# A change to a kernel

A Trainium2 kernel in raw Bass. Each change is traced through the code before it is run; then its result is given, and at the end why.

## The inputs

From the reference program:

~~~python
kernel_name = 'mk_gnn_resnorm_d1_gnn_r8_8d9e11'
_drawn_inputs = setup_inputs
def setup_inputs(seed: int=0):
    np.random.seed(seed)
    _w = jnp.asarray
    def _rec_inputs():
        import jax
        import jax.numpy as jnp
        _gk = jax.random.key(seed)
        x = -0.000202 + 1 * jax.random.normal(jax.random.fold_in(_gk, 1), (6250, 256), jnp.float32)
        src = jax.random.randint(jax.random.fold_in(_gk, 2), (200000,), 0, 6250, jnp.int32)
        dst = jax.random.randint(jax.random.fold_in(_gk, 3), (200000,), 0, 6250, jnp.int32)
        _o = jnp.argsort(dst, stable=True)
        src = src[_o]
        dst = dst[_o]
        return (x, src, dst)
    x, src, dst = _rec_inputs()
    def _L0_gnn_setup():
        import jax, jax.numpy as jnp
        import numpy as np
        N_NODES = 3125
        N_EDGES = 50000
        D = 256
        key = jax.random.key(seed)
        k1, k2, k3, k4, k5 = jax.random.split(key, 5)
        feat = jax.random.normal(k1, (N_NODES, D), dtype=jnp.float32)
        src = jax.random.randint(k2, (N_EDGES,), 0, N_NODES, dtype=jnp.int32)
        dst = jax.random.randint(k3, (N_EDGES,), 0, N_NODES, dtype=jnp.int32)
        a = float(np.sqrt(6.0 / (D + D)))
        W1 = jax.random.uniform(k4, (D, D), minval=-a, maxval=a, dtype=jnp.float32)
        W2 = jax.random.uniform(k5, (D, D), minval=-a, maxval=a, dtype=jnp.float32)
        b = jnp.zeros((D,), dtype=jnp.float32)
        return {'feat': feat, 'W1': W1, 'W2': W2, 'b': b, 'src': src, 'dst': dst}
    _L0_gnn_all = _L0_gnn_setup()
    _L0_gnn_in = {k: v for k, v in _L0_gnn_all.items() if k in ('W1', 'W2', 'b')}
    del _L0_gnn_all
    return {'x': x, 'src': src, 'dst': dst, 'L0_gnn_W1': _L0_gnn_in['W1'], 'L0_gnn_W2': _L0_gnn_in['W2'], 'L0_gnn_b': _L0_gnn_in['b']}
def setup_inputs(seed=0):
    import zlib
    import numpy as np
    out = dict(_drawn_inputs(seed))
    spreads = {'L0_gnn_b': (0.0, 0.8)}
    factors = {'L0_gnn_W2': 5.306}
    for name, (base, spread) in spreads.items():
        noise = np.random.default_rng([zlib.crc32(name.encode()), seed]).standard_normal(out[name].shape)
        drawn = base * np.exp(spread * noise) if base else spread * noise
        out[name] = jnp.asarray(drawn.astype(out[name].dtype))
    for name, factor in factors.items():
        out[name] = (out[name] * factor).astype(out[name].dtype)
    return out
~~~

## The kernel

This version passes the check below. Parts that the changes do not touch are left out, as marked.

~~~python
from contextlib import ExitStack
import concourse.bass as bass
from concourse import mybir
F32 = mybir.dt.float32
BF16 = mybir.dt.bfloat16
I32 = mybir.dt.int32
U16 = mybir.dt.uint16
F16 = mybir.dt.float16
ALU = mybir.AluOpType
ACT = mybir.ActivationFunctionType
AX_X = mybir.AxisListType.X
P = 128
TILES = 8
RING = 4
QUARTERS = 4
W = 48
NEAR = 4
LAG = 2
LEAD = 2
GATHER_BLOCKS = 23
LIST_N = 4
LIST_T = 2
LISTS_W = 2
KEY_RING = 4
EROW = 64
PAD_ID = 8191
PARTS = 3
X_CHUNKS = 7
HT = 16
UNROLL = 20
FIRST_TURNS = 2
HI_RING = 4
STEP_LEAD = 8
SIGN_GROUPS = (4, 9, 14, 19)
HIGH_ON_ACT = (1, 3, 4, 6)
LOW_ON_DVE = ()
SPAN = 7
BATCH = 4
SLOTS = 8
def build(nc, x, src, dst, w1, w2, bias, out):
    N, D = x.shape
    E = src.shape[0]
    H = D // P
    BLOCKS = -(-N // P)
    BG = GATHER_BLOCKS
    BD = BLOCKS - BG
    ROWS_LAST = N - (BLOCKS - 1) * P
    HIST_GROUPS = -(-E // (P * HT * UNROLL)) * UNROLL
    GROUPS = BG * QUARTERS + 1
    TC = -(-HIST_GROUPS * HT // P)
    TT = TC * P
    GT = -(-(GROUPS + 1) // QUARTERS) * QUARTERS * TILES
    FULL_CHUNKS = E // (P * P)
    REST_ROWS, REST_EDGES = divmod(E - FULL_CHUNKS * P * P, P)
    BC = BLOCKS // X_CHUNKS
    WN = LISTS_W * LIST_N
    WT = LISTS_W * LIST_T
    WB = P // WN
    WQ = WB // QUARTERS
    SETS = -(-BD * WB * LISTS_W // P)
    WE = LIST_T * P
    WROWS = WE // EROW
    ND0 = BG * P
    LKEYS = LIST_N * BLOCKS
    KEYS = LISTS_W * LKEYS
    TAB = SETS * P * LIST_T
    assert TAB >= (BD * WB + 2 * WQ) * WT and SETS * LIST_N < P and E % EROW == 0
    ROW_CHUNKS = TC * P // EROW
    SET_N = P * LIST_N
    assert SET_N & (SET_N - 1) == 0
    TAKEN = GROUPS * TILES + SETS * WE + GROUPS
    y_dram = nc.dram_tensor("y_parts", [BLOCKS * P, PARTS * D], BF16, kind="Internal").ap()
    ctx = ExitStack()
    with ctx:
        def sb(name, shape, dt):
            return ctx.enter_context(nc.sbuf_tensor(name, shape, dt))
        def sem(name):
            return ctx.enter_context(nc.semaphore(name))
# ... lines 79 to 110 left out
        with ph1:
            def sb1(name, shape, dt):
                return ph1.enter_context(nc.sbuf_tensor(name, shape, dt))
# ... lines 114 to 141 left out
            WWORDS = 2 * SETS * WE
# ... lines 143 to 145 left out
            free = words[:, 3 * WWORDS:].bitcast(F32)
            in_group = free[:, 0:GROUPS * TILES]
            in_window = free[:, GROUPS * TILES:GROUPS * TILES + SETS * WE]
            half_lo = words[:, -TT:].bitcast(F32)
            lo_step = words[:, -TT - HT * P:-TT].bitcast(BF16).rearrange("p (k t n) -> p k t n", k=2, t=HT)
            taken = free[:, GROUPS * TILES + SETS * WE:].bitcast(BF16)[:, 0:TAKEN]
            in_reach = words[0:1, -TT - HT * P - 3 * P:].bitcast(F32)[:, 0:GROUPS]
            assert GROUPS <= P and 3 * WWORDS + GROUPS * TILES + SETS * WE + TAKEN // 2 + 1 <= (
                BLOCKS * (PARTS * D + 2) // 2 - TT - HT * P - 3 * P)
            differ = words[:, -TT - HT * P - P:-TT - HT * P].bitcast(F32)
# ... lines 156 to 164 left out
            def ps1(name, shape):
                return ph1.enter_context(nc.psum_tensor(name, shape, F32))
# ... lines 167 to 172 left out
            total_ps = base_ps
            batches = [(s, c, min(4, TC - c)) for s in (1, 0) for c in range(0, TC, 4)]
            DST_BATCHES = len(batches) // 2
            assert UNROLL % HI_RING == 0 and (UNROLL - len(SIGN_GROUPS)) % 2 == 0 and len(SIGN_GROUPS) % 2 == 0
            assert SIGN_GROUPS[0] >= STEP_LEAD - HI_RING and all(b >= a + STEP_LEAD for a, b in
                                                                 zip(SIGN_GROUPS, SIGN_GROUPS[2:] + tuple(q + UNROLL for q in SIGN_GROUPS)))
            with nc.Block() as block:
                @block.sync
                def _(sp):
# ... lines 182 to 201 left out
                    for c in range(X_CHUNKS):
                        if c + 1 in LOW_ON_DVE:
                            sp.wait_ge(s_lo_dve, sum(i <= c + 1 for i in LOW_ON_DVE))
                        else:
                            sp.wait_ge(s_lo3, sum(i + 1 not in LOW_ON_DVE for i in range(c + 1)))
                        sp.dma_start(y_dram[c * BC * P:(c + 1) * BC * P, :].rearrange("(c p) d -> p c d", p=P),
                                     yp_1[:, c * BC:(c + 1) * BC, 0:PARTS * D]
# ... lines 209 to 211 left out
                def _(pool):
# ... lines 213 to 221 left out
                    nc.gpsimd.iota(thr_i[:, :], pattern=[[SET_N, SETS]], base=ND0, channel_multiplier=LIST_N)
                    nc.gpsimd.iota(held_i[0:1, :], pattern=[[P, GT // TILES // QUARTERS], [0, QUARTERS]], base=-LAG * P,
                                   channel_multiplier=0)
                    nc.gpsimd.iota(iota_i[:, :], pattern=[[1, LKEYS]], base=0, channel_multiplier=0)
# ... lines 226 to 245 left out
                    GE = GROUPS * TILES
                    m = [0]
                    def link(ins):
                        m[0] += 1
                        ins.then_inc(s_mask, 1)
                        pool.wait_ge(s_mask, m[0])
                    def within(mask, values, low, high):
                        link(nc.gpsimd.tensor_scalar(mask, values, low, high, ALU.max, ALU.min))
                        link(nc.gpsimd.tensor_tensor(mask, mask, values, ALU.subtract))
                        link(nc.gpsimd.tensor_scalar(mask, mask, 0.0, None, ALU.is_equal))
                    pool.wait_ge(s_near1, 1)
                    within(in_reach[:, :], near[0:1, 0:GROUPS], float(P), float(NEAR * P))
                    pool.wait_ge(s_rel, 1)
                    within(in_group[:, :], rel[:, 0:GE], 0.0, float(W - 1))
# ... lines 260 to 267 left out
                    for c in range(X_CHUNKS):
                        if c + 1 not in LOW_ON_DVE:
                            pool.wait_ge(s_mid, c + 1)
                            b = slice(c * BC, (c + 1) * BC)
# ... lines 272 to 274 left out
                def _(dve):
                    n = [0]
                    def link(ins):
                        n[0] += 1
                        ins.then_inc(s_setup, 1)
                        dve.wait_ge(s_setup, n[0])
# ... lines 281 to 301 left out
                    SHARE = ROW_CHUNKS // 2
# ... lines 303 to 319 left out
                    def factor_hots(j, q):
                        g = j * UNROLL + q
                        for k, n, hots in ((1, BLOCKS, hi_hot1), (0, P, lo_hot1)):
                            if k == 0 and q in SIGN_GROUPS:
                                continue
                            dve.wait_ge(s_hist, g + (1 if k == 1 else HI_RING - 1))
                            half = q % HI_RING if k == 1 else sum(i not in SIGN_GROUPS for i in range(q)) % 2
                            last = nc.vector.tensor_tensor(hots[:, half, :, :], iota_x[:, 0:n, :],
                                                           lohi[:, k, bass.ds(g * HT, HT)].unsqueeze(1)
                                                           .to_broadcast([P, n, HT]), ALU.is_equal)
                        last.then_inc(s_hot1, 1)
                    with nc.vector.Fori(0, FIRST_TURNS) as j:
                        for q in range(UNROLL):
                            factor_hots(j, q)
                    nc.vector.tensor_scalar(idx_tab[:, :], srcT[:, 0:GT], float(N - 1), None, ALU.min)
                    dve.wait_ge(s_basep, 1)
                    link(nc.vector.tensor_tensor(near[0:1, :], base_ps[0:1, 0:GT // TILES], held[0:1, :], ALU.subtract))
                    nc.vector.sem_inc(s_near1, 1)
                    nc.vector.tensor_scalar(base_i[0:1, :], near[0:1, :], 0.0, float(NEAR * P), ALU.max, ALU.min)
                    nc.vector.tensor_tensor(rel[:, :].rearrange("p (g t) -> p g t", t=TILES),
                                            dstT[:, 0:GT].rearrange("p (g t) -> p g t", t=TILES),
# ... lines 341 to 345 left out
                    for s in range(SETS):
                        last = nc.vector.tensor_scalar(wkey[:, 0, s, :], wedge[:, 1, s, :], thr[:, s:s + 1],
                                                       float(LIST_N), ALU.subtract, ALU.min)
                    link(last)
                    link(nc.vector.tensor_scalar(wkey[:, 0, :, :], wkey[:, 0, :, :], -1.0, float(BLOCKS),
# ... lines 351 to 358 left out
                    link(nc.vector.reduce_sum(total[0:1, :], total_ps[0:1, :], axis=AX_X))
                    nc.vector.tensor_scalar(general[0:1, :], total[0:1, :], float(E + GROUPS), None,
                                            ALU.not_equal).then_inc(s_flag, 1)
                    dve.wait_ge(s_histall, 1)
# ... lines 363 to 371 left out
                    for c in range(X_CHUNKS):
                        if c not in HIGH_ON_ACT:
                            for b in range(c * BC, (c + 1) * BC):
                                last = nc.vector.tensor_scalar(yp[:, b, 0, :], xs[:, b, :], rs[:, b:b + 1], None,
                                                               ALU.mult)
                            last.then_inc(s_hi, 1)
                            dve.wait_ge(s_hi, sum(i not in HIGH_ON_ACT for i in range(c + 1)))
                        else:
                            dve.wait_ge(s_hi_act, sum(i in HIGH_ON_ACT for i in range(c + 1)))
                        for b in range(c * BC, (c + 1) * BC):
# ... lines 382 to 405 left out
                    def steps(j):
                        for at, q in enumerate(SIGN_GROUPS):
                            g = j * UNROLL + q
                            act.wait_ge(s_hist, g - (STEP_LEAD - HI_RING - 1))
                            for t in range(HT):
                                last = nc.scalar.activation(lo_step[:, at % 2, t, :], iota_b[:, :], ACT.Sign,
                                                            bias=half_lo[:, bass.ds(g * HT + t, 1)])
                            last.then_inc(s_step, 1)
# ... lines 414 to 441 left out
                def _(pe):
                    pe.wait_ge(s_const, 1)
                    for b, (k, c, m) in enumerate(batches):
                        pe.wait_ge(s_edgef if k else s_edgef_src, 1)
                        if b >= 2:
                            pe.wait_ge(s_trc, b - 1)
# ... lines 448 to 465 left out
                    def histogram(j, q):
                        g = j * UNROLL + q
                        pe.wait_ge(s_hot1, g + 1)
                        if q in SIGN_GROUPS:
                            at = SIGN_GROUPS.index(q)
                            pe.wait_ge(s_step, j * len(SIGN_GROUPS) + (at + 1))
                        half = sum(i not in SIGN_GROUPS for i in range(q)) % 2
                        for t in range(HT):
                            if q in SIGN_GROUPS:
                                last = nc.tensor.matmul(step_ps[:, 0:BLOCKS], lo_step[:, at % 2, t, :],
                                                        hi_hot1[:, q % HI_RING, :, t], start=False, stop=False)
                            else:
                                last = nc.tensor.matmul(hist_ps[:, 0:BLOCKS], lo_hot1[:, half, :, t],
                                                        hi_hot1[:, q % HI_RING, :, t], start=False, stop=False)
# ... lines 480 to 500 left out
                    for at in range(0, TAKEN, 512):
                        n = min(512, TAKEN - at)
                        last = nc.tensor.matmul(total_ps[0:1, 0:n], ones_b[:, :], taken[:, at:at + n],
                                                start=(at == 0), stop=(at + n == TAKEN))
# ... lines 505 to 510 left out
        with ph2:
            def sb2(name, shape, dt):
                return ph2.enter_context(nc.sbuf_tensor(name, shape, dt))
            def ps2(name, shape, dt=F32):
                return ph2.enter_context(nc.psum_tensor(name, shape, dt))
# ... lines 516 to 551 left out
            s_grp = sem("s_grp")
            s_acc = sem("s_acc")
            s_spread = sem("s_spread")
            s_lo = sem("s_lo")
# ... lines 556 to 559 left out
            s_gb = sem("s_gb")
            s_near = sem("s_near")
            s_g0 = sem("s_g0")
            def pair(name):
                return [sem(f"{name}0"), sem(f"{name}1")]
# ... lines 565 to 568 left out
            CW = H * W
            STEPS = max(BG, BD - LEAD) + LAG
            LOOP = (LAG + 1, min(BG, BD - LEAD))
            SPLIT = [0] + [BLOCKS * i // (WB - 1) for i in range(WB)]
            def parts_of(j):
                if not isinstance(j, int):
                    return (QUARTERS, True, True, True, True)
                c = j + LEAD
                return (max(0, min(QUARTERS, GROUPS - j * QUARTERS)) if j >= 0 else 0, c < BD, 1 <= c <= BD,
                        LAG <= j < BG + LAG, LAG <= c < BD + LAG)
            def run(engine, step):
                for j in range(-LEAD, LOOP[0]):
                    step(j)
                with engine.Fori(*LOOP) as j:
                    step(j)
                for j in range(LOOP[1], STEPS):
                    step(j)
            def landed(j, q):
                return (j * (QUARTERS // RING) + (q // RING + 1)) * (16 * TILES)
            def turn(j, k):
                n = j - LAG + 1 - LEAD if k == 1 else j - LAG + 2 + LEAD
                return max(1, min(n, (BD, BG)[k] + 1)) if isinstance(j, int) else n
            def block_of(j, k):
                return j - LAG + k * BG
            with nc.Block() as block:
                @block.sync
                def _(sp):
                    def load(j, k):
                        b = block_of(j, k)
                        n = ROWS_LAST if isinstance(b, int) and b == BLOCKS - 1 else P
                        sp.dma_start(xb[0:n, k, :], x[bass.ds(b * P, n), :]).then_inc(s_xb[k], 16)
                    def finish(j, k, more):
                        b = block_of(j, k)
                        n = ROWS_LAST if isinstance(b, int) and b == BLOCKS - 1 else P
                        sp.wait_ge(s_o[k], j - LAG + 1)
                        sp.dma_start(out[bass.ds(b * P, n), :], o_sb[0:n, :]).then_inc(s_out[k], 16)
                        if more:
                            load(j + 1, k)
                        sp.wait_ge(s_out[k], (j - LAG) * 16 + 16)
                        sp.sem_inc(s_stored[k], 1)
                    def step(j):
                        for k in (1, 0):
                            if parts_of(j)[3 + k]:
                                finish(j + k * LEAD, k, not isinstance(j, int) or parts_of(j + 1)[3 + k])
                    def steps():
                        load(LAG, 1)
                        load(LAG, 0)
                        for k in range(2):
                            sp.sem_inc(s_stored[k], 1)
                        for j in range(LAG - LEAD, LAG):
                            step(j)
                        with nc.sync.Fori(LAG, LOOP[1]) as j:
                            step(j)
                        for j in range(LOOP[1], STEPS):
                            step(j)
                    steps()
                @block.gpsimd
                def _(pool):
                    def gathers(j, q):
                        pool.wait_ge(s_idx, j * QUARTERS + (q + 1))
                        nc.gpsimd.nop(nofuse=True)
                        pool.wait_ge(s_grp, j * QUARTERS + (q + 1))
                        nc.gpsimd.nop(nofuse=True)
                        for t in range(TILES):
                            nc.gpsimd.indirect_dma_start(
                                out=y_rows[:, q % RING, t, :], out_offset=None, in_=y_dram[:, :],
                                in_offset=bass.IndirectOffsetOnAxis(ap=idx8[:, q % RING, t:t + 1], axis=0)
                            ).then_inc(s_rows[q % RING], 16)
# ... lines 637 to 642 left out
                    nc.gpsimd.nop(nofuse=True)
                    with nc.gpsimd.Fori(0, GROUPS // QUARTERS) as j:
                        for q in range(QUARTERS):
                            gathers(j, q)
                    for g in range(GROUPS // QUARTERS * QUARTERS, GROUPS):
                        gathers(g // QUARTERS, g % QUARTERS)
                @block.scalar
                def _(act):
                    def copy_idx(j, q):
                        nc.scalar.copy(idx8[:, q % RING, :], idx_tab[:, bass.ds((j * QUARTERS + q) * TILES, TILES)]
                                       ).then_inc(s_idx, 1)
                    def spread(Q):
                        act.wait_ge(s_lo, Q + 1)
                        nc.scalar.copy(spread_lo[:, :, :],
                                       lo_tab[:, bass.ds(Q * (WQ * WT), WQ * WT)].unsqueeze(2)
                                       .to_broadcast([P, WQ * WT, P])).then_inc(s_spread, 1)
                    def keep_counts(j, i):
                        act.wait_ge(s_win, j * WB + (i + 3))
                        if i == 0:
                            act.wait_ge(s_dense, j + 1)
                        at = counts[:, bass.ds(j % 2, 1), :, i * WN:(i + 1) * WN].rearrange("p o s d -> p (o s) d")
                        nc.scalar.copy(at, win_ps[:, i % 2, 0:KEYS].rearrange("p (d s) -> p s d", s=BLOCKS)
                                       ).then_inc(s_cnt, 1)
                    def block_sums(j):
                        act.wait_ge(s_near, j)
                        act.wait_ge(s_g0, j - LAG + 1)
                        nc.scalar.copy(gb[:, :, :], gT[:, bass.ds((j % 2) * H, H), 0:P]).then_inc(s_gb, 1)
                        nc.scalar.copy(cb[0:1, :], cnt[0:1, bass.ds(j % 2, 1), 0:P].rearrange("p o n -> p (o n)")
                                       ).then_inc(s_gb, 1)
                    def copy_uvT(j, k):
                        act.wait_ge(s_uvT[k], j - LAG + 2)
                        act.wait_ge(s_prod[1 - k], turn(j, k))
                        nc.scalar.copy(uvT[:, :, :], uvT_ps[:, :].rearrange("p (h n) -> p h n", n=P)
                                       ).then_inc(s_uvc[k], 1)
                    def row_norm(j, k):
                        act.wait_ge(s_emb[k], j - LAG + 2)
                        nc.scalar.activation(ysum[:, k, :], emb[:, k, :], ACT.Square, accum_out=ss[:, k:k + 1]
                                             ).then_inc(s_sq[k], 1)
                        act.wait_ge(s_sq[k], j - LAG + 1)
                        nc.scalar.activation(nrm[:, k:k + 1], ss[:, k:k + 1], ACT.Sqrt).then_inc(s_norm[k], 1)
                    def row_std(j, k):
                        act.wait_ge(s_var[k], j - LAG + 1)
                        nc.scalar.activation(std[:, k:k + 1], veps[:, k:k + 1], ACT.Sqrt).then_inc(s_std[k], 1)
                    def step(j):
                        groups, windows, _, end0, end1 = parts_of(j)
                        c = j + LEAD
                        more = not isinstance(j, int) or c + 1 < BD
                        for q in range(QUARTERS):
                            for i in range(WQ):
                                if (q, i) == (2, 0) and end1:
# ... lines 693 to 705 left out
                                if (q, i) == (1, 2) and end0:
                                    copy_uvT(j, 0)
                                if i == 1 and windows and (q < QUARTERS - 1 or more):
                                    spread(c * QUARTERS + (q + 2))
                            if not isinstance(j, int) or 0 <= j and j * QUARTERS + q + RING < GROUPS:
                                act.wait_ge(s_rows[q % RING], landed(j, q))
                                copy_idx(j, q + RING)
# ... lines 713 to 718 left out
                def _(pe):
                    def group(j, q):
                        g = j * QUARTERS + q
                        pe.wait_ge(s_rows[q % RING], landed(j, q))
                        pe.wait_ge(s_hot, g + 1)
                        pe.wait_ge(s_acc, g + 1)
                        for h in range(H):
                            for t in range(TILES):
                                for m in range(PARTS):
                                    at = m * D + h * P
                                    nc.tensor.matmul(grp_ps[:, q % 2, h * W:(h + 1) * W], y_rows[:, q % RING, t, at:at + P],
                                                     hot[:, q % 2, t, :], start=(t == 0 and m == 0),
                                                     stop=(t == TILES - 1 and m == PARTS - 1))
                        for t in range(TILES):
                            last = nc.tensor.matmul(grp_ps[0:1, q % 2, CW:CW + W], ones_b[:, :], hot[:, q % 2, t, :],
                                                    start=(t == 0), stop=(t == TILES - 1))
                        last.then_inc(s_grp, 1)
                    def window(j, i):
                        if i % WQ == 0:
                            pe.wait_ge(s_lo, j * QUARTERS + (i // WQ + 2))
                        pe.wait_ge(s_key, j * WB + (i + 1))
                        pe.wait_ge(s_cnt, j * WB + (i + 1))
                        for t in range(WT):
                            at = t // LIST_T * LKEYS
                            last = nc.tensor.matmul(win_ps[:, i % 2, at:at + LKEYS],
                                                    lo_hot[:, (i // WQ) % 2, (i % WQ) * WT + t, :],
                                                    key_hot[:, i % KEY_RING, t, :],
                                                    start=(t % LIST_T == 0), stop=(t % LIST_T == LIST_T - 1))
                        last.then_inc(s_win, 1)
                    def product(j, i):
                        if i == 1:
                            if isinstance(j, int) and j == 1:
                                pe.wait_ge(s_zero, 1)
                            pe.wait_ge(s_cnt, j * WB + 2)
                            pe.wait_ge(s_uv[1], j)
                        for s in range(SPLIT[i], SPLIT[i + 1]):
                            lhsT = counts[:, bass.ds((j + 1) % 2, 1), s, :].rearrange("p o d -> p (o d)")
                            for m in range(PARTS) if s > 0 else reversed(range(PARTS)):
                                n = D + 1 if m == PARTS - 1 else D
                                last = nc.tensor.matmul(g_ps[:, 1, 0:n], lhsT, yp_1[:, s, m * D:m * D + n],
                                                        start=(s == 0 and m == PARTS - 1),
                                                        stop=(s == BLOCKS - 1 and m == PARTS - 1))
                        if i == WB - 1:
                            last.then_inc(s_dense, 1)
                    def turn_sums(j):
                        pe.wait_ge(s_gb, 2 * (j - LAG) + 2)
                        pe.wait_ge(s_uv[0], j - LAG + 1)
                        for h in range(H):
                            nc.tensor.transpose(g_ps[:, 0, h * P:(h + 1) * P], gb[:, h, :], ident[:, :])
                        nc.tensor.matmul(g_ps[:, 0, D:D + 1], cb[0:1, :], ones_b[0:1, 0:1],
                                         start=True, stop=True).then_inc(s_g0, 1)
                    def turn_uv(j, k):
                        pe.wait_ge(s_uv[k], j - LAG + 2)
                        pe.wait_ge(s_uvc[1 - k], turn(j, k))
                        for i in range(2):
                            for h in range(H):
                                last = nc.tensor.transpose(uvT_ps[:, (i * H + h) * P:(i * H + h + 1) * P],
                                                           uv[:, i, h * P:(h + 1) * P], ident[:, :])
                        last.then_inc(s_uvT[k], 1)
                    def weights(j, k):
                        pe.wait_ge(s_uvc[k], j - LAG + 2)
                        pe.wait_ge(s_emb[1 - k], turn(j, k))
                        for i, w in enumerate((w1_sb, w2_sb)):
                            for h in range(H):
                                last = nc.tensor.matmul(emb_ps[:, 0:D], uvT[:, i * H + h, :], w[:, h, :],
                                                        start=(i == 0 and h == 0), stop=(i == 1 and h == H - 1))
                        last.then_inc(s_prod[k], 1)
                    def step(j):
                        groups, windows, products, end0, end1 = parts_of(j)
                        c = j + LEAD
                        for q in range(QUARTERS):
                            if q < groups:
                                group(j, q)
                            for i in range(q * WQ, (q + 1) * WQ):
                                if windows:
                                    window(c, i)
                                if products:
                                    product(c, i)
                                if i == WQ - 1 and end0:
                                    turn_sums(j)
                                if i == 2 and end1:
                                    turn_uv(c, 1)
                                if i == WQ and end1:
                                    weights(c, 1)
                                if i == WQ + 1 and end0:
                                    turn_uv(j, 0)
                                if i == 2 * WQ - 1 and end0:
                                    weights(j, 0)
                    nc.tensor.sem_inc(s_grp, RING)
                    nc.tensor.sem_inc(s_win, 2)
                    nc.tensor.sem_inc(s_dense, 2)
                    nc.tensor.sem_inc(s_g0, 1)
                    for k in range(2):
                        nc.tensor.sem_inc(s_uvT[k], 1)
                        nc.tensor.sem_inc(s_prod[k], 1)
                    run(nc.tensor, step)
                @block.vector
                def _(dve):
                    def one_hots(j, q):
                        g = j * QUARTERS + q
                        dve.wait_ge(s_grp, g + (RING - 1))
                        nc.vector.tensor_tensor(hot[:, q % 2, :, :],
                                                iota_f[:, 0:W].unsqueeze(1).to_broadcast([P, TILES, W]),
                                                rel[:, bass.ds(g * TILES, TILES)].unsqueeze(2).to_broadcast([P, TILES, W]),
                                                ALU.is_equal).then_inc(s_hot, 1)
                    def accumulate(j, g, half):
                        if isinstance(g, int) and g == 0:
                            dve.wait_ge(s_zero, 1)
                        base = nc.vector.value_load(base_i[0:1, bass.ds(g, 1)], min_val=0, max_val=NEAR * P)
                        dve.wait_ge(s_grp, g + (RING + 1))
                        at = gT[:, bass.ds((j % 2) * H, H), bass.ds(base, W)]
                        nc.vector.tensor_tensor(at, at, grp_ps[:, half, 0:CW].rearrange("p (h w) -> p h w", h=H), ALU.add)
                        at = cnt[0:1, bass.ds(j % 2, 1), bass.ds(base, W)].rearrange("p o w -> p (o w)")
                        nc.vector.tensor_tensor(at, at, grp_ps[0:1, half, CW:CW + W], ALU.add).then_inc(s_acc, 1)
                        dve.wait_ge(s_acc, g + 3)
                    def move_on(j):
                        if not isinstance(j, int) or j > LAG:
                            dve.wait_ge(s_gb, 2 * (j - LAG))
                        keep = (NEAR - 1) * P + W
                        new, old = bass.ds((j % 2) * H, H), bass.ds(((j + 1) % 2) * H, H)
                        nc.vector.tensor_copy(gT[:, new, 0:keep], gT[:, old, P:P + keep])
                        nc.vector.tensor_copy(gT[:, new, keep:], zeros[:, :, :])
                        new, old = bass.ds(j % 2, 1), bass.ds((j + 1) % 2, 1)
                        nc.vector.tensor_copy(cnt[0:1, new, 0:keep], cnt[0:1, old, P:P + keep])
                        nc.vector.tensor_copy(cnt[0:1, new, keep:], zeros[0:1, 0:1, :]).then_inc(s_near, 1)
                        dve.wait_ge(s_near, j)
                    def place_hots(Q, half):
                        dve.wait_ge(s_spread, Q + 1)
                        if not isinstance(Q, int) or Q > 1:
                            dve.wait_ge(s_win, Q * WQ - (WQ - 2))
                        nc.vector.tensor_tensor(lo_hot[:, half, :, :],
                                                iota_h[:, 0:P].unsqueeze(1).to_broadcast([P, WQ * WT, P]),
                                                spread_lo[:, :, :], ALU.is_equal).then_inc(s_lo, 1)
                    def key_hots(j, i):
                        if not isinstance(j, int) or j * WB + i >= KEY_RING:
                            dve.wait_ge(s_win, j * WB + (i + 3 - KEY_RING))
                        for t in range(WT):
                            last = nc.vector.tensor_scalar(key_hot[:, i % KEY_RING, t, :], iota_h[:, :],
                                                           key_tab[:, bass.ds((j * WB + i) * WT + t, 1)], None,
                                                           ALU.is_equal)
                        last.then_inc(s_key, 1)
                    def sums(j, k):
                        b = block_of(j, k)
                        if k == 0:
                            dve.wait_ge(s_g0, j - LAG + 2)
                        else:
                            dve.wait_ge(s_dense, j + 1)
                        dve.wait_ge(s_xb[k], (j - LAG) * 16 + 16)
                        dve.wait_ge(s_uvT[1 - k], turn(j, k))
                        nc.vector.tensor_scalar(has[:, k:k + 1], g_ps[:, k, D:D + 1], 0.0, None, ALU.is_gt)
                        nc.vector.scalar_tensor_tensor(out=uv[:, 0, :], in0=g_ps[:, k, 0:D],
                                                       scalar=rs[:, bass.ds(b, 1)], in1=xb[:, k, :],
                                                       op0=ALU.mult, op1=ALU.add)
                        nc.vector.scalar_tensor_tensor(out=uv[:, 1, :], in0=g_ps[:, k, 0:D],
                                                       scalar=rs[:, bass.ds(b, 1)], in1=xb[:, k, :],
                                                       op0=ALU.mult, op1=ALU.mult).then_inc(s_uv[k], 1)
                    LINKS = 8
                    def link(ins, j, k, at):
                        ins.then_inc(s_v[k], 1)
                        dve.wait_ge(s_v[k], (j - LAG) * LINKS + at)
                    def embed(j, k):
                        dve.wait_ge(s_prod[k], j - LAG + 2)
                        link(nc.vector.scalar_tensor_tensor(out=emb[:, k, :], in0=emb_ps[:, 0:D], scalar=has[:, k:k + 1],
                                                            in1=bias_sb[:, :], op0=ALU.mult, op1=ALU.add), j, k, 1)
                        nc.vector.scalar_tensor_tensor(out=emb[:, k, :], in0=emb[:, k, :], scalar=0.01,
                                                       in1=emb[:, k, :], op0=ALU.mult, op1=ALU.max).then_inc(s_emb[k], 1)
                    def residual(j, k):
                        dve.wait_ge(s_norm[k], j - LAG + 1)
                        link(nc.vector.tensor_scalar(nrm[:, k:k + 1], nrm[:, k:k + 1], 1e-12, None, ALU.max), j, k, 2)
                        link(nc.vector.reciprocal(inv[:, k:k + 1], nrm[:, k:k + 1]), j, k, 3)
                        link(nc.vector.scalar_tensor_tensor(out=ysum[:, k, :], in0=emb[:, k, :], scalar=inv[:, k:k + 1],
                                                            in1=xb[:, k, :], op0=ALU.mult, op1=ALU.add), j, k, 4)
                        link(nc.vector.bn_stats(stats[:, k, :], ysum[:, k, :]), j, k, 5)
                        nc.vector.nop(nofuse=True)
                        link(nc.vector.bn_aggr(mv[:, k, :], stats[:, k, :]), j, k, 6)
                        nc.vector.tensor_scalar(veps[:, k:k + 1], mv[:, k, 1:2], 1e-5, None, ALU.add).then_inc(s_var[k], 1)
                    def layer_norm(j, k):
                        dve.wait_ge(s_std[k], j - LAG + 1)
                        link(nc.vector.reciprocal(rstd[:, k:k + 1], std[:, k:k + 1]), j, k, 7)
                        dve.wait_ge(s_stored[1 - k], turn(j, k))
                        nc.vector.tensor_scalar(o_sb[:, :], ysum[:, k, :], mv[:, k, 0:1], rstd[:, k:k + 1],
                                                ALU.subtract, ALU.mult).then_inc(s_o[k], 1)
                        nc.vector.sem_inc(s_v[k], 1)
                    def step(j):
                        groups, windows, _, end0, end1 = parts_of(j)
                        c = j + LEAD
                        for q in range(QUARTERS):
                            i = q * WQ
                            if windows:
                                key_hots(c, i)
                            if q < groups:
                                one_hots(j, q + 1)
                            if q == 1 and end0:
                                sums(j, 0)
                            if windows:
                                key_hots(c, i + 1)
                            if q == 0 and end1:
                                sums(c, 1)
                            if q == 3 and end1:
                                layer_norm(c, 1)
                            if q == 3 and end0:
                                residual(j, 0)
                            if windows:
                                key_hots(c, i + 2)
                            if windows and (q < QUARTERS - 1 or not isinstance(j, int) or c + 1 < BD):
                                place_hots(c * QUARTERS + (q + 1), (q + 1) % 2)
                            if not isinstance(j, int) or 0 < j * QUARTERS + q <= GROUPS:
                                accumulate(j - 1 if q == 0 else j, j * QUARTERS + q - 1, (q + 1) % 2)
                            if q == 0 and (not isinstance(j, int) or j > 0):
                                move_on(j)
                            if q == 2 and end1:
                                residual(c, 1)
                            if q == 2 and end0:
                                embed(j, 0)
                            if windows:
                                key_hots(c, i + 3)
                            if q == 1 and end1:
                                embed(c, 1)
                            if q == 3 and end0:
                                layer_norm(j, 0)
                    nc.vector.sem_inc(s_acc, 2)
                    nc.vector.sem_inc(s_lo, 1)
                    nc.vector.sem_inc(s_cnt, 2)
                    for k in range(2):
                        nc.vector.sem_inc(s_uv[k], 1)
                        nc.vector.sem_inc(s_uvc[k], 1)
                        nc.vector.sem_inc(s_emb[k], 1)
                    one_hots(0, 0)
                    place_hots(0, 0)
                    run(nc.vector, step)
        ph3 = ExitStack()
        with ph3:
            def sb3(name, shape, dt):
                return ph3.enter_context(nc.sbuf_tensor(name, shape, dt))
            def ps3(name, shape):
                return ph3.enter_context(nc.psum_tensor(name, shape, F32))
            PASSES = BLOCKS // SPAN
            NODES = SPAN * P
            LISTS = next(n for n in range(P, 0, -1) if E % n == 0 and E // n % (SLOTS * BATCH) == 0)
            EDGES = E // LISTS
            TURNS = EDGES // (SLOTS * BATCH)
            BATCHES = TURNS * SLOTS
            LINKS3 = 8
            assert PASSES * SPAN == BLOCKS
            p_src = sb3("p_src", [P, EDGES], I32)
            p_dsti = sb3("p_dsti", [P, EDGES], I32)
            p_dst = sb3("p_dst", [P, EDGES], F32)
            p_iotai = sb3("p_iotai", [P, NODES], I32)
            p_iota = sb3("p_iota", [P, NODES], F16)
            p_zeros = sb3("p_zeros", [P, D + 1], BF16)
            p_rownum = sb3("p_rownum", [P, SLOTS, BATCH], I32)
            p_rows = sb3("p_rows", [P, SLOTS, BATCH, PARTS * D], BF16)
            p_hot = sb3("p_hot", [P, 2, BATCH, NODES], F16)
            p_x = sb3("p_x", [P, D], F32)
            p_has = sb3("p_has", [P, 1], F32)
            p_uv = sb3("p_uv", [P, 2, D], F32)
            p_uvT = sb3("p_uvT", [P, 2 * H, P], F32)
            p_emb = sb3("p_emb", [P, D], F32)
            p_y = sb3("p_y", [P, D], F32)
            p_out = sb3("p_out", [P, D], F32)
            p_ss = sb3("p_ss", [P, 1], F32)
            p_norm = sb3("p_norm", [P, 1], F32)
            p_inv = sb3("p_inv", [P, 1], F32)
            p_stats = sb3("p_stats", [P, 6], F32)
            p_mv = sb3("p_mv", [P, 2], F32)
            p_veps = sb3("p_veps", [P, 1], F32)
            p_std = sb3("p_std", [P, 1], F32)
            p_rstd = sb3("p_rstd", [P, 1], F32)
            sum_ps = ps3("sum_ps", [P, SPAN, 512])
            turn_ps = ps3("turn_ps", [P, 512])
            q_pad = sem("q_pad"); q_edges = sem("q_edges"); q_iota = sem("q_iota"); q_setup = sem("q_setup")
            q_zeros = sem("q_zeros")
            q_num = sem("q_num")
            q_rows = [sem(f"q_rows{b}") for b in range(SLOTS)]
            q_hot = sem("q_hot")
            q_batch = sem("q_batch")
            q_move = sem("q_move")
            q_sums = sem("q_sums")
            q_x = sem("q_x"); q_uv = sem("q_uv"); q_turned = sem("q_turned"); q_uvT = sem("q_uvT")
            q_prod = sem("q_prod"); q_emb = sem("q_emb"); q_sq = sem("q_sq"); q_norm = sem("q_norm")
            q_v = sem("q_v"); q_var = sem("q_var"); q_std = sem("q_std"); q_out = sem("q_out")
            q_done = sem("q_done"); q_stored = sem("q_stored")
            def run_passes(engine, one_pass):
                with engine.Fori(0, PASSES - 1) as p:
                    one_pass(p)
                one_pass(PASSES - 1)
            def run_batches(engine, p, batch):
                with engine.Fori(0, TURNS) as t:
                    for b in range(SLOTS):
                        batch(p * TURNS + t, (p * TURNS + t) * SLOTS + b, b, t)
            def rows_of(p, i):
                return ROWS_LAST if isinstance(p, int) and p * SPAN + i == BLOCKS - 1 else P
            def when_general(engine):
                flag = engine.value_load(general[0:1, 0:1], min_val=0, max_val=1)
                return engine.If(flag > 0)
            with nc.Block() as block:
                @block.sync
                def _(sp):
                    with when_general(nc.sync):
                        sp.wait_ge(q_pad, 1)
                        sp.dma_start(p_src[0:LISTS, :], src.rearrange("(q e) -> q e", e=EDGES)).then_inc(q_edges, 16)
                        sp.dma_start(p_dsti[0:LISTS, :], dst.rearrange("(q e) -> q e", e=EDGES)).then_inc(q_edges, 16)
                        sp.wait_ge(q_edges, 32)
                        def stores(p):
                            for i in range(SPAN):
                                at = p * (SPAN * P) + i * P
                                n = rows_of(p, i)
                                sp.dma_start(p_x[0:n, :], x[bass.ds(at, n), :]).then_inc(q_x, 16)
                                sp.wait_ge(q_out, p * SPAN + (i + 1))
                                sp.dma_start(out[bass.ds(at, n), :], p_out[0:n, :]).then_inc(q_done, 16)
                                sp.wait_ge(q_done, (p * SPAN + (i + 1)) * 16)
                                sp.sem_inc(q_stored, 1)
                        sp.sem_inc(q_stored, 1)
                        run_passes(nc.sync, stores)
                @block.gpsimd
                def _(pool):
                    with when_general(nc.gpsimd):
                        nc.gpsimd.memset(p_src[:, :], 0)
                        nc.gpsimd.memset(p_dsti[:, :], PAD_ID)
                        nc.gpsimd.memset(p_x[:, :], 0.0)
                        nc.gpsimd.drain().then_inc(q_pad, 1)
                        nc.gpsimd.iota(p_iotai[:, :], pattern=[[1, NODES]], base=0,
                                       channel_multiplier=0).then_inc(q_iota, 1)
                        def gathers(turn, n, slot, t):
                            pool.wait_ge(q_num, n + 1)
                            nc.gpsimd.nop(nofuse=True)
                            pool.wait_ge(q_batch, n + 1)
                            nc.gpsimd.nop(nofuse=True)
                            for k in range(BATCH):
                                nc.gpsimd.indirect_dma_start(
                                    out=p_rows[:, slot, k, :], out_offset=None, in_=y_dram[:, :],
                                    in_offset=bass.IndirectOffsetOnAxis(ap=p_rownum[:, slot, k:k + 1], axis=0)
                                ).then_inc(q_rows[slot], 16)
# ... lines 1052 to 1056 left out
                        def numbers(turn, n, slot, t):
                            act.wait_ge(q_batch, n + 1)
                            nc.scalar.copy(p_rownum[:, slot, :],
                                           p_src[:, bass.ds(t * (SLOTS * BATCH) + slot * BATCH, BATCH)]
                                           ).then_inc(q_num, 1)
# ... lines 1062 to 1079 left out
                        def batch(turn, n, slot, t):
                            pe.wait_ge(q_rows[slot], turn * (16 * BATCH) + 16 * BATCH)
                            pe.wait_ge(q_hot, n + 1)
                            for k in range(BATCH):
                                for i in range(SPAN):
                                    lhsT = p_hot[:, slot % 2, k, i * P:(i + 1) * P]
                                    for m in range(PARTS):
                                        nc.tensor.matmul(sum_ps[:, i, 0:D], lhsT, p_rows[:, slot, k, m * D:(m + 1) * D],
                                                         start=False, stop=False, skip_group_check=True)
                                    last = nc.tensor.matmul(sum_ps[:, i, D:D + 1], lhsT, ones_b[:, :],
                                                            start=False, stop=False, skip_group_check=True)
                            last.then_inc(q_batch, 1)
# ... lines 1092 to 1121 left out
                        def one_hots(turn, n, slot, t):
                            dve.wait_ge(q_batch, n + (SLOTS - 1))
                            for k in range(BATCH):
                                last = nc.vector.tensor_scalar(
                                    p_hot[:, slot % 2, k, :], p_iota[:, :],
                                    p_dst[:, bass.ds(t * (SLOTS * BATCH) + (slot * BATCH + k), 1)], None, ALU.is_equal)
                            last.then_inc(q_hot, 1)
                        def link(ins, n, at):
                            ins.then_inc(q_v, 1)
                            dve.wait_ge(q_v, n * LINKS3 + at)
# ... lines 1132 to 1178 left out
_INS = ['x', 'src', 'dst', 'L0_gnn_W1', 'L0_gnn_W2', 'L0_gnn_b']
def kernel(**inputs):
# ... lines 1181 to 1186 left out
    for name in _INS:
        a = _np.ascontiguousarray(inputs[name])
        arrays[f"in_{name}_dram"] = a
        args.append(nc.dram_tensor(f"in_{name}_dram", a.shape, _mybir.dt.from_np(a.dtype), kind="ExternalInput").ap())
    shape = tuple(inputs['x'].shape)
    args.append(nc.dram_tensor("out_0_dram", shape, _mybir.dt.float32, kind="ExternalOutput").ap())
# ... lines 1193 to 1196 left out
~~~

## The check

Each version is built for the chip and then run in the instruction-level simulator with its race detector on. The run must end, and the outputs must be finite and agree with the reference within bounds. A version can fail by a data race, a semaphore race, a deadlock, NaN or inf, wrong values, a read of memory that it has not written, or a refusal by the build. The simulator fills memory that was never written with NaN and refuses most reads of bytes that still belong to an earlier tile.

## Change 1, to the kernel above

~~~diff
--- before.py
+++ after.py
@@ -826,14 +826,17 @@
                             dve.wait_ge(s_zero, 1)
                         base = nc.vector.value_load(base_i[0:1, bass.ds(g, 1)], min_val=0, max_val=NEAR * P)
                         dve.wait_ge(s_grp, g + (RING + 1))
+                        dve.wait_ge(s_acc, g + 2)
+                        if not isinstance(j, int) or j > 0:
+                            dve.wait_ge(s_near, j)
                         at = gT[:, bass.ds((j % 2) * H, H), bass.ds(base, W)]
                         nc.vector.tensor_tensor(at, at, grp_ps[:, half, 0:CW].rearrange("p (h w) -> p h w", h=H), ALU.add)
                         at = cnt[0:1, bass.ds(j % 2, 1), bass.ds(base, W)].rearrange("p o w -> p (o w)")
                         nc.vector.tensor_tensor(at, at, grp_ps[0:1, half, CW:CW + W], ALU.add).then_inc(s_acc, 1)
-                        dve.wait_ge(s_acc, g + 3)
                     def move_on(j):
                         if not isinstance(j, int) or j > LAG:
                             dve.wait_ge(s_gb, 2 * (j - LAG))
+                        dve.wait_ge(s_acc, j * QUARTERS + 2)
                         keep = (NEAR - 1) * P + W
                         new, old = bass.ds((j % 2) * H, H), bass.ds(((j + 1) % 2) * H, H)
                         nc.vector.tensor_copy(gT[:, new, 0:keep], gT[:, old, P:P + keep])
@@ -841,7 +844,6 @@
                         new, old = bass.ds(j % 2, 1), bass.ds((j + 1) % 2, 1)
                         nc.vector.tensor_copy(cnt[0:1, new, 0:keep], cnt[0:1, old, P:P + keep])
                         nc.vector.tensor_copy(cnt[0:1, new, keep:], zeros[0:1, 0:1, :]).then_inc(s_near, 1)
-                        dve.wait_ge(s_near, j)
                     def place_hots(Q, half):
                         dve.wait_ge(s_spread, Q + 1)
                         if not isinstance(Q, int) or Q > 1:
@@ -924,14 +926,14 @@
                                 place_hots(c * QUARTERS + (q + 1), (q + 1) % 2)
                             if not isinstance(j, int) or 0 < j * QUARTERS + q <= GROUPS:
                                 accumulate(j - 1 if q == 0 else j, j * QUARTERS + q - 1, (q + 1) % 2)
-                            if q == 0 and (not isinstance(j, int) or j > 0):
-                                move_on(j)
                             if q == 2 and end1:
                                 residual(c, 1)
                             if q == 2 and end0:
                                 embed(j, 0)
                             if windows:
                                 key_hots(c, i + 3)
+                            if q == 0 and (not isinstance(j, int) or j > 0):
+                                move_on(j)
                             if q == 1 and end1:
                                 embed(c, 1)
                             if q == 3 and end0:
~~~

### Trace

1. The diff, hunk by hunk:
   - `accumulate`: adds `dve.wait_ge(s_acc, g + 2)` and, for j other than integer 0, `dve.wait_ge(s_near, j)`. Both stand before the adds into `gT` and `cnt`. It drops the trailing `dve.wait_ge(s_acc, g + 3)`.
   - `move_on`: adds `dve.wait_ge(s_acc, j * QUARTERS + 2)` before the copies.
   - `move_on`: drops the trailing `dve.wait_ge(s_near, j)`.
   - `step`: for q == 0, `move_on(j)` moves from before `key_hots(c, i + 3)` to after it.

   No shape, bank or buffer changes.

2. Constants. N = 6250 gives BLOCKS = 49, BG = 23, BD = 26, GROUPS = 23*4+1 = 93. STEPS = max(23, 24)+2 = 26 and LOOP = (3, 23). WN = 8, WB = 16, WQ = 4. Integer steps are -2..2 and 23..25; the Fori covers 3..22.

3. Values of `s_acc`. `nc.vector.sem_inc(s_acc, 2)` sets 2, and each `accumulate` adds 1, so group g leaves g+3. The new wait for g+2 is met by group g-1. First trips: g = 0 needs 2, the initial value; g = 1 needs 3, left by g = 0. Is the read-modify-write of overlapping `gT` columns still ordered? The Trainium skill's VectorE page says the drain does not make a same-engine read-after-write safe and a semaphore does. The wait for g+2 stands in front of the next add, so the chain holds.

4. Values of `s_near`. `move_on(j)` carries one increment on its last copy, so after step j the value is j. At step 1, q = 0, `accumulate(0, 3, 1)` has inner j = 0 and skips the wait. `move_on(1)` then gives 1, and `accumulate(1, 4, 0)` at q = 1 waits for 1. In the loop at j = 10, q = 0 the inner value is 9, already reached; q = 1 waits for 10, which `move_on(10)` supplies. Can an add into the new half precede its copy? No: that wait sits before the add. The next `move_on` reads the old half after an `s_acc` wait, and the accumulate before it waited on `s_near`, so copy-to-copy order holds too.

5. Does `key_hots` before `move_on` close a cycle? For i = 3 it needs `s_win` at c*16+2. Window (c-1, 15) leaves (c-1)*16+18 = c*16+2, which belongs to the previous step. The printed part of that step needs only `s_near` at j-1 for `block_sums(j-1)`, already given. No cycle is seen here; part of the scalar step is left out.

6. The new wait in `move_on`, by numbers. The last accumulate before it is g = 4j-1, leaving 4j+2, exactly the threshold. j = 1: needs 6, group 3 leaves 6. j = 10: needs 42, group 39 leaves 42. j = 23: needs 94, group 91 leaves 94. All these pass.

7. What happens past the last group? The guard on accumulation is `0 < j * QUARTERS + q <= GROUPS`. At j = 23, q = 1 gives 93 <= 93, so group 92 runs and leaves 95. q = 2 and 3 give 94 and 95, which are skipped. At j = 24, q = 0 gives 96 <= 93, false: no accumulate.

8. The guard on `move_on` is only `q == 0 and (not isinstance(j, int) or j > 0)`. The tail `for j in range(LOOP[1], STEPS)` includes 24 and 25, so `move_on(24)` is issued. It waits for `s_acc` >= 24*4+2 = 98. The total available is 2 + 93 = 95. The only printed increments are the initial 2 and the one in `accumulate`, and the old thresholds match them. The wait is never met.

9. Would anything run around it? The wait is on the vector queue, so every later vector instruction stays behind it. `block_sums(24)` lies within end0 (2 <= 24 < 25) and needs `s_near` at 24, which is only incremented behind that wait. The remaining outputs of that step are never stored, and the general path's third block is not reached.

10. Weighing. The ordering of the adds and copies survives, and the moved call closes no cycle. The single fault is the threshold 98 against a final 95 at step 24, independent of schedule and data. No earlier race was found in the printed lines. The forecast is a hang in the second phase near its end, with the vector queue stuck on `s_acc`.

Verdict before the run: it deadlocks (chance of passing: 3 in 100).

### Result

The version deadlocked.

~~~text
DeadlockException: Deadlock detected!
simulate(): machine quiescent with 9 timeline(s) still parked — deadlock:
  The program has branches, so an instruction said to be still to come may never run.
  Core 0: DVE is stuck at I-9450 (TensorCopy, kernel.py:842): s_acc (Sem154) is 95 and must be >= 98. Everything found on this core that adds to it has run; DVE I-9341 (TensorTensor, kernel.py:835) is the last in program order.
  Core 0: ACT is stuck at I-4155 (EventSemaphore, just before kernel.py:669): s_near (Sem162) is 23 and must be >= 24. DVE I-9453 (TensorCopy, kernel.py:846) would add 1, but comes 3 instructions after I-9450, where DVE is stuck; 1 more instruction would add to it.
  Core 0: PE is stuck at I-7313 (EventSemaphore, just before kernel.py:767): s_gb (Sem161) is 44 and must be >= 46. ACT I-4156 (TensorCopy, kernel.py:669) would add 1, but comes 1 instruction after I-4155, where ACT is stuck; 1 more instruction would add to it.
  Core 0: SP is stuck at I-3330 (DMACopy, kernel.py:604): s_o1 (Sem187) is 24 and must be >= 25. DVE I-9485 (TensorScalarPtr, kernel.py:901) would add 1, but comes 21 instructions after I-9450, where DVE is stuck; 1 more instruction would add to it.
  Core 0: PL is stuck at I-9555 (EventSemaphore, just before kernel.py:1014): barrier_Pool_Activation_PE_DVE_SP_gather (Sem96) is 0 and must be >
~~~

## Trying a fix

Step 8 found this fault. DVE stands at the copy behind `move_on(24)`'s wait: 98 is 24*4+2, 95 is 2 plus 93 groups. ACT's missing 24 on `s_near` follows from it. The wait needs a cap at GROUPS+2 in the integer tail, which also covers step 25's 102.

~~~diff
--- before.py
+++ after.py
@@ -837,5 +837,5 @@
                         if not isinstance(j, int) or j > LAG:
                             dve.wait_ge(s_gb, 2 * (j - LAG))
-                        dve.wait_ge(s_acc, j * QUARTERS + 2)
+                        dve.wait_ge(s_acc, min(j * QUARTERS, GROUPS) + 2 if isinstance(j, int) else j * QUARTERS + 2)
                         keep = (NEAR - 1) * P + W
                         new, old = bass.ds((j % 2) * H, H), bass.ds(((j + 1) % 2) * H, H)
~~~

Steps 24 and 25 now wait for 95, which group 92 supplies; loop steps reach at most 90 and stay unchanged. `move_on(25)` has no new add before it, but its wait for 46 on `s_gb` follows `block_sums(24)`, which waited for `s_near` at 24, so its copies stay ordered. The remaining risk is a race that the hang hid, in these last steps or the third block. A pass is likely. Chance of passing: 88 in 100.

The patched version passed the check.

The run confirms that a threshold of 95 at steps 24 and 25 lets the kernel end with accepted outputs and no reported race, and that the hang hid no second fault that the check finds on these inputs; the patched version was not run on a chip. The patch cures the fault: each wait still covers the last add made before it. It gives up no part of the change, and no other printed place needs mending.

## Why change 1 failed

The rule comes from the code and the message: a wait must not ask for more than the total of its increments. Before the change `move_on` had no `s_acc` wait; each `accumulate` waited for its own increment with `dve.wait_ge(s_acc, g + 3)`, so the threshold could not outrun the groups. A chip would hang too, since the Trainium skill's "Debugging Trainium Hangs" page names unsatisfiable semaphore waits as a cause of hangs; not run.

The trace in hindsight. The forecast before the first run was right, and step 8 decided it.

Step 4 is false in "the accumulate before it waited on `s_near`" as a general claim. No `accumulate` lies between `move_on(24)` and `move_on(25)`; there the order comes from `dve.wait_ge(s_gb, 2 * (j - LAG))`, 46, which `block_sums(24)` gives only after `s_near` reaches 24.

Step 6 is false in "The last accumulate before it is g = 4j-1" as a general claim: it holds up to j = 23, while before `move_on(24)` and `move_on(25)` the last is group 92, as step 7 implies.

Step 5 is false in "needs only `s_near` at j-1": `window` also waits on `s_key`, `s_cnt` and `s_lo`, and `block_sums` on `s_g0`. It also rested on a partly omitted scalar step. The patched version keeps the moved call and passes, which settles the doubt about a cycle in the simulator.

To carry over. When a wait tied to one guarded producer is added to a consumer with a wider guard, compute its threshold at every tail step and compare it with the producer's final count.
